# First version of a hand-synchronised two-layer LoRA residual kernel with split-float32r matmuls and statically scheduled engine queues

A Trainium2 kernel in raw Bass, reviewed for correctness before it was run.

## The reference

~~~python
import numpy as np
import jax
import jax.numpy as jnp
def _softmax(x, axis=-1):
    return jax.nn.softmax(x, axis=axis)
def _gelu(x):
    return jax.nn.gelu(x, approximate=True)
def _silu(x):
    return jax.nn.silu(x)
def _sigmoid(x):
    return jax.nn.sigmoid(x)
def _layernorm(x, axis=-1, eps=1e-05):
    m = jnp.mean(x, axis=axis, keepdims=True)
    v = jnp.var(x, axis=axis, keepdims=True)
    return (x - m) / jnp.sqrt(v + eps)
def _scatter_add(tgt, idx, src, axis=0):
    return tgt.at[idx].add(src)
def _segment_sum(src, seg, n):
    return jax.ops.segment_sum(src, seg, n)
kernel_name = 'mk_cond_resid_d2_seqx_r4_ffe75e'
def setup_inputs(seed: int=0):
    np.random.seed(seed)
    _w = jnp.asarray
    def _rec_inputs():
        import jax
        import jax.numpy as jnp
        _rk = jax.random.key(seed)
        x = -0.000125 + 0.9999 * jax.random.normal(jax.random.fold_in(_rk, 1), (8, 256, 1024), jnp.float32)
        _lenS = 256 - jax.random.randint(jax.random.fold_in(_rk, 7), (8,), 0, max(1, 256 // 4) + 1, jnp.int32)
        _lenS2 = 256 - jax.random.randint(jax.random.fold_in(_rk, 8), (8,), 0, max(1, 256 // 4) + 1, jnp.int32)
        itok_B_0_2 = jax.random.randint(jax.random.fold_in(_rk, 11), (8,), 0, 3, jnp.int32)
        itok_B_0_23 = jax.random.randint(jax.random.fold_in(_rk, 12), (8,), 0, 24, jnp.int32)
        return (x, itok_B_0_2, itok_B_0_23)
    x, itok_B_0_2, itok_B_0_23 = _rec_inputs()
    def _L0_cond_setup():
        import jax, jax.numpy as jnp
        import numpy as np
        B, S, D_IN, D_OUT = (4, 512, 1024, 1024)
        R, NUM_LABELERS = (32, 5)
        LORA_SCALING = 16 / 32
        key = jax.random.key(seed)
        k1, k2, k3, k4, k5 = jax.random.split(key, 5)
        x = jax.random.normal(k1, (B, S, D_IN), dtype=jnp.float32)
        labeler_index = jax.random.randint(k2, (B,), 0, NUM_LABELERS, dtype=jnp.int64)
        W = jax.random.normal(k3, (D_OUT, D_IN), dtype=jnp.float32) * 0.02
        lora_A = jax.random.normal(k4, (NUM_LABELERS, D_IN, R), dtype=jnp.float32) * 0.02
        lora_B_w = jax.random.normal(k5, (D_OUT, R), dtype=jnp.float32) * 0.02
        return {'x': x, 'labeler_index': labeler_index, 'W': W, 'lora_A': lora_A, 'lora_B_w': lora_B_w}
    _L0_cond_all = _L0_cond_setup()
    _L0_cond_in = {k: v for k, v in _L0_cond_all.items() if k in ('W', 'lora_A', 'lora_B_w')}
    del _L0_cond_all
    def _L1_cond_setup():
        import jax, jax.numpy as jnp
        import numpy as np
        R = 16
        ALPHA = 32
        SCALING = ALPHA / R
        SLOTS = 32
        IN_F = 1024
        OUT_F = 1024
        B, T = (8, 256)
        key = jax.random.key(seed)
        k1, k2, k3, k4, k5, k6 = jax.random.split(key, 6)
        x = jax.random.normal(k1, (B, T, IN_F), dtype=jnp.float32)
        adapter_mapping = jax.random.randint(k2, (B,), 0, SLOTS, dtype=jnp.int32)
        W = jax.random.normal(k3, (OUT_F, IN_F), dtype=jnp.float32) * 0.02
        b = jax.random.normal(k4, (OUT_F,), dtype=jnp.float32) * 0.02
        lora_As = jax.random.normal(k5, (SLOTS, IN_F, R), dtype=jnp.float32) * 0.02
        lora_Bs = jax.random.normal(k6, (SLOTS, R, OUT_F), dtype=jnp.float32) * 0.02
        return {'x': x, 'adapter_mapping': adapter_mapping, 'W': W, 'b': b, 'lora_As': lora_As, 'lora_Bs': lora_Bs}
    _L1_cond_all = _L1_cond_setup()
    _L1_cond_in = {k: v for k, v in _L1_cond_all.items() if k in ('W', 'b', 'lora_As', 'lora_Bs')}
    del _L1_cond_all
    return {'x': x, 'itok_B_0_2': itok_B_0_2, 'itok_B_0_23': itok_B_0_23, 'L0_cond_W': _L0_cond_in['W'], 'L0_cond_lora_A': _L0_cond_in['lora_A'], 'L0_cond_lora_B_w': _L0_cond_in['lora_B_w'], 'L1_cond_W': _L1_cond_in['W'], 'L1_cond_b': _L1_cond_in['b'], 'L1_cond_lora_As': _L1_cond_in['lora_As'], 'L1_cond_lora_Bs': _L1_cond_in['lora_Bs']}
def reference(x, itok_B_0_2, itok_B_0_23, L0_cond_W, L0_cond_lora_A, L0_cond_lora_B_w, L1_cond_W, L1_cond_b, L1_cond_lora_As, L1_cond_lora_Bs):
    import jax
    import jax.numpy as jnp
    def _L0_cond_ref(x, labeler_index, W, lora_A, lora_B_w):
        import jax, jax.numpy as jnp
        import numpy as np
        B, S, D_IN, D_OUT = (4, 512, 1024, 1024)
        R, NUM_LABELERS = (32, 5)
        LORA_SCALING = 16 / 32
        base = jnp.einsum('bsi,oi->bso', x, W)
        labelers_A = lora_A[labeler_index]
        low = jnp.einsum('bsi,bir->bsr', x, labelers_A)
        delta = jnp.einsum('bsr,or->bso', low, lora_B_w) * LORA_SCALING
        return base + delta
    def _L1_cond_ref(x, adapter_mapping, W, b, lora_As, lora_Bs):
        import jax, jax.numpy as jnp
        import numpy as np
        R = 16
        ALPHA = 32
        SCALING = ALPHA / R
        SLOTS = 32
        IN_F = 1024
        OUT_F = 1024
        B, T = (8, 256)
        base_out = jnp.einsum('bti,oi->bto', x, W) + b
        A = lora_As[adapter_mapping]
        Bm = lora_Bs[adapter_mapping]
        lora_h = jnp.einsum('bti,bir->btr', x, A)
        lora_out = jnp.einsum('btr,bro->bto', lora_h, Bm)
        return base_out + lora_out * SCALING
    x = x + _L0_cond_ref(x, itok_B_0_2, L0_cond_W, L0_cond_lora_A, L0_cond_lora_B_w)
    x = x + _L1_cond_ref(x, itok_B_0_23, L1_cond_W, L1_cond_b, L1_cond_lora_As, L1_cond_lora_Bs)
    return x
_drawn_inputs = setup_inputs
def setup_inputs(seed=0):
    import zlib
    import numpy as np
    out = dict(_drawn_inputs(seed))
    spreads = {}
    factors = {'L1_cond_b': 5.047}
    for name, (base, spread) in spreads.items():
        noise = np.random.default_rng([zlib.crc32(name.encode()), seed]).standard_normal(out[name].shape)
        drawn = base * np.exp(spread * noise) if base else spread * noise
        out[name] = jnp.asarray(drawn.astype(out[name].dtype))
    for name, factor in factors.items():
        out[name] = (out[name] * factor).astype(out[name].dtype)
    return out
~~~

## The kernel

A first version; none has passed the check yet.

The kernel computes x + L0(x) and then y + L1(y), each layer being a dense matmul plus a LoRA term selected per batch row, over four chunks of 512 tokens. In the dense products each fp32 operand is split into a float32r high part and a low remainder, and three single-pass matmuls stand in for one fp32 matmul. Weights stay resident in SBUF, and layer 0's output stays on chip as layer 1's input. One Python cost model fixes the order of each engine's queue, and hand-placed semaphores connect the queues.

~~~python
from contextlib import ExitStack
import concourse.bass as bass
from concourse import mybir
ACT = mybir.ActivationFunctionType
ALU = mybir.AluOpType
F32 = mybir.dt.float32
F32R = mybir.dt.float32r
NC = 4
T = 512
NK = 8
NO = 8
R = 32
NB = 7
NR = 4
NZ = 2
SCALE = (16.0 / 32.0, 32.0 / 16.0)
def pe_program():
    prog, pos = [], 0.0
    tile_end, la_end, lt_end, start = {}, {}, {}, {}
    def put(entry, cost):
        nonlocal pos
        prog.append(entry)
        pos += cost
    for ph in range(2 * NC):
        start[ph] = pos
        first = 4 if ph == 0 else 0
        mains = [(o, k) for k in range(NK) for o in range(first)]
        mains += [(o, k) for o in range(first, NO) for k in range(NK)]
        at_a = 11 if ph == 0 else 0
        low = [(k, t) for k in range(NK) for t in range(4)]
        done, waiting, turned, ready = {}, [], None, None
        for i, (o, k) in enumerate(mains):
            for j in range(3):
                put(("mm", ph, o, k, j), 1)
                n = 3 * (i - at_a) + j
                if 0 <= n < 2 * len(low):
                    put(("la", ph, *low[n // 2], n % 2), 0.14)
                    if n == 2 * len(low) - 1:
                        la_end[ph] = pos
                        turned = i + 3
            if i == turned:
                put(("lt", ph), 1)
                lt_end[ph] = pos
                ready = i + 4
            if k == NK - 1:
                waiting.append(o)
            if ready is not None and i >= ready:
                for x in waiting:
                    put(("lb", ph, x), 1)
                    tile_end[ph * NO + x] = pos
                waiting = []
        assert not waiting
    return prog, tile_end, la_end, lt_end, start
def bass_two_lora_layers(nc, x, lab0, lab1, w0, a0, b0, w1, bias, a1, b1, ident, out):
    prog, tile_end, la_end, lt_end, start = pe_program()
    w_d = (w0, w1)
    items = []
    for k in range(NK):
        items += [("x", 0, k), ("w", 0, k, 0)]
        if k == 1:
            items.append(("a", 0))
        if k == 4:
            items += [("b", 0, 0), ("b", 0, 1)]
    items += [("w", 0, k, 1) for k in range(NK)]
    items += [("w", 1, k, h) for h in range(2) for k in range(NK)]
    items = [(3.5 * (n - 2), it) for n, it in enumerate(items)]
    assert items[-1][0] < start[1]
    for c in range(NC):
        s0, s1 = start[2 * c], start[2 * c + 1]
        late = 150 if c == 0 else 90
        items.append((s0 + late, ("a", 2 * c + 1)))
        items += [(s0 + late + 6 + 4 * h, ("b", 2 * c + 1, h)) for h in range(2)]
        if c + 1 < NC:
            items += [(s1 + 20 + 6 * k, ("x", c + 1, k)) for k in range(NK)]
            items.append((s1 + 90, ("a", 2 * c + 2)))
    items.sort(key=lambda e: e[0])
    number = {it: n for n, (_, it) in enumerate(items)}
    ctx = ExitStack()
    with ctx:
        def sb(name, shape, dt):
            return ctx.enter_context(nc.sbuf_tensor(name, shape, dt))
        def sem(name):
            return ctx.enter_context(nc.semaphore(name))
        wh = [sb(f"wh{l}", [128, NK, 1024], F32R) for l in range(2)]
        wl = [sb(f"wl{l}", [128, NK, 1024], F32R) for l in range(2)]
        vh = [sb(f"vh{l}", [128, NK, T], F32R) for l in range(2)]
        vl = [sb(f"vl{l}", [128, NK, T], F32R) for l in range(2)]
        astk = sb("astk", [128, 2 * NK * 2 * R], F32R)
        bstk = [sb(f"bstk{l}", [128, 1024], F32R) for l in range(2)]
        pstk = sb("pstk", [128, T], F32R)
        low = [sb(f"low{l}", [128, 4, 4, R], F32) for l in range(2)]
        lowq = sb("lowq", [128, 4, R], F32)
        raw = [sb(f"raw{i}", [128, 512], F32) for i in range(NR)]
        zt = [sb(f"zt{i}", [128, T], F32) for i in range(NZ)]
        idt = sb("idt", [128, 128], F32)
        bias_t = sb("bias_t", [128, NO], F32)
        ps = [ctx.enter_context(nc.psum_tensor(f"ps{i}", [128, 512], F32)) for i in range(8)]
        pl = ps[7]
        s_raw = [sem(f"s_raw{i}") for i in range(NR)]
        s_con = sem("s_con")
        s_hi = sem("s_hi")
        s_lo = sem("s_lo")
        s_mm = sem("s_mm")
        s_la = sem("s_la")
        s_lt = sem("s_lt")
        s_q = sem("s_q")
        s_l4 = sem("s_l4")
        s_ph = sem("s_ph")
        s_pl = sem("s_pl")
        s_t = sem("s_t")
        s_y = sem("s_y")
        s_yh = sem("s_yh")
        s_ev = sem("s_ev")
        s_z0 = sem("s_z0")
        s_zo = [sem(f"s_zo{i}") for i in range(NZ)]
        def a_view(l):
            w = 2 * R if l == 0 else R
            return astk[:, 0:2 * NK * w].rearrange("p (b k w) -> p b k w", b=2, k=NK)
        def dmas(it):
            return {"x": 1, "w": 1, "a": 2}.get(it[0]) or (4 if it[1] % 2 == 0 else 8)
        landed, total = [], [0] * NR
        for n, (_, it) in enumerate(items):
            total[n % NR] += 16 * dmas(it)
            landed.append(total[n % NR])
        def wait_raw(eng, n):
            eng.wait_ge(s_raw[n % NR], landed[n])
        def raw_a(n, l):
            r = R if l == 0 else R // 2
            return raw[n % NR][:, 0:2 * NK * r].rearrange("p (b k r) -> p b k r", b=2, k=NK)
        def tile_of(ph, o):
            return ph * NO + o
        sp, act, dve = [], [], []
        def load(n, it):
            def emit(eng):
                if n >= NR:
                    eng.wait_ge(s_lo, n - NR + 1)
                slot, done = raw[n % NR], s_raw[n % NR]
                if it[0] == "x":
                    eng.dma_start(slot[:, :], x[it[1], it[2]]).then_inc(done, 16)
                elif it[0] == "w":
                    eng.dma_start(slot[:, :], w_d[it[1]][it[2], it[3]]).then_inc(done, 16)
                elif it[0] == "a":
                    c, l = divmod(it[1], 2)
                    labels, table, top = ((lab0, a0, 4), (lab1, a1, 31))[l]
                    dst = raw_a(n, l)
                    for b in range(2):
                        v = eng.value_load(labels[:, 2 * c + b:2 * c + b + 1], min_val=0, max_val=top)
                        src = table[bass.ds(v, 1)].rearrange("s p f -> (s p) f")
                        eng.dma_start(dst[:, b].rearrange("p k r -> p (k r)"), src).then_inc(done, 16)
                else:
                    c, l = divmod(it[1], 2)
                    h = it[2]
                    if l == 0:
                        for q in range(4):
                            eng.dma_start(slot[q * R:(q + 1) * R, :], b0[h]).then_inc(done, 16)
                        return
                    for b in range(2):
                        v = eng.value_load(lab1[:, 2 * c + b:2 * c + b + 1], min_val=0, max_val=31)
                        src = b1[bass.ds(v, 1), h].rearrange("s r f -> (s r) f")
                        for q in range(4):
                            p = q * R + b * R // 2
                            eng.dma_start(slot[p:p + R // 2, :], src).then_inc(done, 16)
            return emit
        def parts(n, it):
            if it[0] == "x":
                return raw[n % NR][:, :], vh[0][:, it[2], :], vl[0][:, it[2], :], 1.0
            if it[0] == "w":
                o = slice(512 * it[3], 512 * (it[3] + 1))
                return raw[n % NR][:, :], wh[it[1]][:, it[2], o], wl[it[1]][:, it[2], o], 1.0
            l = it[1] % 2
            if it[0] == "a":
                r = R if l == 0 else R // 2
                st = a_view(l).rearrange("p b k w -> p (b k) w")
                return raw_a(n, l).rearrange("p b k r -> p (b k) r"), st[:, :, 0:r], st[:, :, r:2 * r], 1.0
            o = slice(512 * it[2], 512 * (it[2] + 1))
            return raw[n % NR][:, :], bstk[l][:, o], bstk[l][:, o], SCALE[l]
        def high(n, it):
            src, hi, _, scale = parts(n, it)
            def emit(eng):
                wait_raw(eng, n)
                if it[0] == "x" and it[1] > 0:
                    eng.wait_ge(s_ev, tile_of(2 * it[1] - 1, 0))
                if it[0] == "a" and it[1] > 0:
                    eng.wait_ge(s_la, it[1])
                if it[0] == "b" and it[1] > 1:
                    eng.wait_ge(s_mm, tile_of(it[1] - 1, 0))
                eng.activation(hi, src, ACT.Copy, scale=scale).then_inc(s_hi, 1)
            return emit
        def lows(n, it):
            src, hi, lo, scale = parts(n, it)
            def emit(eng):
                eng.wait_ge(s_hi, n + 1)
                if it[0] != "b":
                    eng.tensor_tensor(lo, src, hi.bitcast(F32), ALU.subtract).then_inc(s_lo, 1)
                    return
                for q in (1, 3):
                    rows = slice(q * R, (q + 1) * R)
                    ins = eng.scalar_tensor_tensor(out=lo[rows], in0=src[rows], scalar=scale,
                                                   in1=hi[rows].bitcast(F32), op0=ALU.mult, op1=ALU.subtract)
                ins.then_inc(s_lo, 1)
            return emit
        for n, (p, it) in enumerate(items):
            sp.append((p - 40, load(n, it)))
            act.append((p, high(n, it)))
            dve.append((p + 1.5, lows(n, it)))
        def tokens(c):
            return [(t, t // 2) for t in range(4)]
        def low_view(l):
            w = 2 * R if l == 0 else R
            return pl[:, 0:4 * w].rearrange("p (t w) -> p t w", t=4)
        def copy_q(ph):
            l = ph % 2
            r = R if l == 0 else R // 2
            def emit(eng):
                eng.wait_ge(s_la, ph + 1)
                eng.activation(lowq[:, :, 0:r], low_view(l)[:, :, r:2 * r], ACT.Copy).then_inc(s_q, 1)
            return emit
        def sum_low(ph):
            l = ph % 2
            r = R if l == 0 else R // 2
            def emit(eng):
                eng.wait_ge(s_q, ph + 1)
                if ph == 1:
                    eng.wait_ge(s_z0, 1)
                for b in range(1 if l == 0 else 2):
                    ts = slice(0, 4) if l == 0 else slice(2 * b, 2 * b + 2)
                    for t in range(ts.start, ts.stop):
                        dst = low[l][:, t, :, b * r:(b + 1) * r]
                        pp = low_view(l)[:, t, 0:r].unsqueeze(1).to_broadcast([128, 4, r])
                        qq = lowq[:, t, 0:r].unsqueeze(1).to_broadcast([128, 4, r])
                        ins = eng.tensor_tensor(dst, pp, qq, ALU.add)
                ins.then_inc(s_l4, 1)
            return emit
        def high_p(ph):
            def emit(eng):
                eng.wait_ge(s_lt, ph + 1)
                eng.activation(pstk[:, :], pl[:, :], ACT.Copy).then_inc(s_ph, 1)
            return emit
        def low_p(ph):
            def emit(eng):
                eng.wait_ge(s_ph, ph + 1)
                eng.tensor_tensor(pstk[64:128, :], pl[64:128, :], pstk[64:128, :].bitcast(F32),
                                  ALU.subtract).then_inc(s_pl, 1)
            return emit
        for ph in range(2 * NC):
            act.append((la_end[ph] + 0.5, copy_q(ph)))
            dve.append((la_end[ph] + 2.5, sum_low(ph)))
            act.append((lt_end[ph] + 0.5, high_p(ph)))
            dve.append((lt_end[ph] + 3.5, low_p(ph)))
        def first_add(g):
            ph, o = divmod(g, NO)
            l = ph % 2
            def emit(eng):
                eng.wait_ge(s_mm, g + 1)
                bank = ps[g % NB]
                if l == 0:
                    eng.tensor_tensor(bank[:, :], bank[:, :], vl[0][:, o, :].bitcast(F32),
                                      ALU.add).then_inc(s_t, 1)
                else:
                    if g == NO:
                        eng.wait_ge(s_con, 32)
                    eng.scalar_tensor_tensor(out=bank[:, :], in0=bank[:, :], scalar=bias_t[:, o:o + 1],
                                             in1=vl[1][:, o, :].bitcast(F32), op0=ALU.add,
                                             op1=ALU.add).then_inc(s_t, 1)
            return emit
        def blocks0(g):
            return (g // (2 * NO)) * NO + g % NO
        def second_add(g):
            ph, o = divmod(g, NO)
            n = blocks0(g)
            def emit(eng):
                eng.wait_ge(s_t, g + 1)
                bank = ps[g % NB]
                if ph % 2 == 0:
                    eng.tensor_tensor(bank[:, :], bank[:, :], vh[0][:, o, :].bitcast(F32),
                                      ALU.add).then_inc(s_y, 1)
                else:
                    if n >= NZ:
                        eng.wait_ge(s_zo[n % NZ], 16 * (n // NZ))
                    eng.tensor_tensor(zt[n % NZ][:, :], bank[:, :], vh[1][:, o, :].bitcast(F32),
                                      ALU.add).then_inc(s_ev, 1)
            return emit
        def high_y(g):
            o = g % NO
            def emit(eng):
                eng.wait_ge(s_y, blocks0(g) + 1)
                eng.activation(vh[1][:, o, :], ps[g % NB][:, :], ACT.Copy).then_inc(s_yh, 1)
            return emit
        def low_y(g):
            o = g % NO
            def emit(eng):
                eng.wait_ge(s_yh, blocks0(g) + 1)
                eng.tensor_tensor(vl[1][:, o, :], ps[g % NB][:, :], vh[1][:, o, :].bitcast(F32),
                                  ALU.subtract).then_inc(s_ev, 1)
            return emit
        def store(g):
            n = blocks0(g)
            def emit(eng):
                eng.wait_ge(s_ev, g + 1)
                eng.dma_start(out[g // (2 * NO), g % NO], zt[n % NZ][:, :]).then_inc(s_zo[n % NZ], 16)
            return emit
        free_at = 0.0
        for g in range(2 * NC * NO):
            e = max(tile_end[g], free_at)
            free_at = e + 8
            dve.append((e + 0.5, first_add(g)))
            dve.append((e + 3.5, second_add(g)))
            if (g // NO) % 2 == 0:
                act.append((e + 6.0, high_y(g)))
                dve.append((e + 8.4, low_y(g)))
            else:
                sp.append((e + 7.0, store(g)))
        for queue in (sp, act, dve):
            queue.sort(key=lambda e: e[0])
        with nc.Block() as block:
            @block.sync
            def _(eng):
                for n, (_, emit) in enumerate(sp):
                    if n == 3:
                        eng.dma_start(idt[:, :], ident).then_inc(s_con, 16)
                        eng.dma_start(bias_t[:, :], bias).then_inc(s_con, 16)
                    emit(eng)
                for i in range(NZ):
                    eng.wait_ge(s_zo[i], 16 * (NC * NO // NZ))
            @block.scalar
            def _(eng):
                for _, emit in act:
                    emit(eng)
            @block.vector
            def _(eng):
                eng.memset(low[1][:, :, :, :], 0.0).then_inc(s_z0, 1)
                for _, emit in dve:
                    emit(eng)
            @block.tensor
            def _(eng):
                for entry in prog:
                    kind, ph = entry[0], entry[1]
                    c, l = divmod(ph, 2)
                    if kind == "mm":
                        _, _, o, k, j = entry
                        g = tile_of(ph, o)
                        wn = number["w", l, k, o // 4]
                        if j == 0:
                            if k == 0 and g >= NB:
                                eng.wait_ge(s_ev, g - NB + 1)
                            if c == 0:
                                eng.wait_ge(s_hi, wn + 1)
                            if l == 0:
                                eng.wait_ge(s_hi, number["x", c, k] + 1)
                            else:
                                eng.wait_ge(s_ev, tile_of(ph - 1, k) + 1)
                        elif j == 1 and l == 0:
                            eng.wait_ge(s_lo, number["x", c, k] + 1)
                        elif j == 2 and c == 0:
                            eng.wait_ge(s_lo, wn + 1)
                        w = (wl if j == 2 else wh)[l][:, k, 128 * o:128 * (o + 1)]
                        v = (vl if j == 1 else vh)[l][:, k, :]
                        eng.matmul(ps[g % NB][:, :], w, v, start=(k == 0 and j == 0), stop=False)
                    elif kind == "la":
                        _, _, k, t, j = entry
                        if k == 0 and t == 0 and j == 0:
                            eng.wait_ge(s_lo, number["a", ph] + 1)
                            if ph:
                                eng.wait_ge(s_pl, ph)
                        v = (vh if j == 0 else vl)[l][:, k, 128 * t:128 * (t + 1)]
                        if l == 0:
                            eng.wait_ge(s_lo, number["x", c, k] + 1)
                        ins = eng.matmul(low_view(l)[:, t, :], v, a_view(l)[:, t // 2, k, :],
                                         start=(k == 0 and t == 0 and j == 0), stop=(k == NK - 1 and j == 1),
                                         skip_group_check=True)
                        if k == NK - 1 and t == 3 and j == 1:
                            ins.then_inc(s_la, 1)
                    elif kind == "lt":
                        if ph == 0:
                            eng.wait_ge(s_con, 32)
                        eng.wait_ge(s_l4, ph + 1)
                        for t in range(4):
                            ins = eng.transpose(pl[:, 128 * t:128 * (t + 1)],
                                                low[l][:, t].rearrange("p q r -> p (q r)"), idt[:, :])
                        ins.then_inc(s_lt, 1)
                    else:
                        o = entry[2]
                        eng.wait_ge(s_pl, ph + 1)
                        if l == 1 or c == 0:
                            eng.wait_ge(s_lo, number["b", ph, o // 4] + 1)
                        eng.matmul(ps[tile_of(ph, o) % NB][:, :], bstk[l][:, 128 * o:128 * (o + 1)], pstk[:, :],
                                   start=False, stop=True).then_inc(s_mm, 1)
def kernel(x, itok_B_0_2, itok_B_0_23, L0_cond_W, L0_cond_lora_A, L0_cond_lora_B_w,
           L1_cond_W, L1_cond_b, L1_cond_lora_As, L1_cond_lora_Bs):
    import numpy as np
    import concourse.bacc as bacc
    from concourse.bass_utils import run_bass_kernel_spmd
    def weights(w):
        w = np.asarray(w).reshape(2, 512, NK, 128)
        return np.ascontiguousarray(w.transpose(2, 0, 3, 1))
    def down(a, r):
        a = np.asarray(a)
        n = a.shape[0]
        return np.ascontiguousarray(a.reshape(n, NK, 128, r).transpose(0, 2, 1, 3)).reshape(n, 128, NK * r)
    xs = np.asarray(x).reshape(NC, T, NK, 128)
    lora_b0 = np.asarray(L0_cond_lora_B_w).reshape(2, 512, 32)
    lora_b1 = np.asarray(L1_cond_lora_Bs).reshape(32, 16, 2, 512)
    arrays = {
        "x": np.ascontiguousarray(xs.transpose(0, 2, 3, 1)),
        "lab0": np.ascontiguousarray(itok_B_0_2).reshape(1, 8),
        "lab1": np.ascontiguousarray(itok_B_0_23).reshape(1, 8),
        "w0": weights(L0_cond_W),
        "a0": down(L0_cond_lora_A, 32),
        "b0": np.ascontiguousarray(lora_b0.transpose(0, 2, 1)),
        "w1": weights(L1_cond_W),
        "bias": np.ascontiguousarray(np.asarray(L1_cond_b).reshape(NO, 128).T),
        "a1": down(L1_cond_lora_As, 16),
        "b1": np.ascontiguousarray(lora_b1.transpose(0, 2, 1, 3)),
        "ident": np.eye(128, dtype=np.float32),
    }
    nc = bacc.Bacc("TRN2", target_bir_lowering=False, num_devices=1, dynamic_dma_scratch_size=512)
    args = {n: nc.dram_tensor(f"in_{n}", a.shape, mybir.dt.from_np(a.dtype), kind="ExternalInput").ap()
            for n, a in arrays.items()}
    out = nc.dram_tensor("out_z", (NC, NO, 128, T), F32, kind="ExternalOutput").ap()
    bass_two_lora_layers(nc, **args, out=out)
    r = run_bass_kernel_spmd(nc, [{f"in_{n}": a for n, a in arrays.items()}], core_ids=[0])
    z = np.asarray(r.results[0]["out_z"])
    return np.ascontiguousarray(z.transpose(0, 3, 1, 2)).reshape(8, 256, 1024)
~~~

## The check

The check is the build for the chip, then a run in the instruction-level simulator with its race detector on. The run must end, and the outputs must be finite and agree with the reference within bounds. The ways it can end:

A. it passes
B. a data race: two accesses to the same memory (SBUF, PSUM or DRAM) that nothing orders, a PSUM bank conflict among them
C. a semaphore race: a wait that different increments can meet, or an increment or clear that is not ordered with a wait and can change what the wait sees
D. deadlock or hang: instructions wait on each other for ever, whether the build finds the cycle, the simulator stops, or the run times out
E. NaN or inf turns up in an output or on the way
F. wrong values: finite, but they differ from the reference by more than the check allows
G. a read of memory that was never written or still holds another tile's data, or an access out of bounds
H. the build refuses the kernel: no space, an operand or instruction that the hardware rules do not allow, or a check of the builder such as low-precision accumulation
I. the chip stops the program with an error

## The review, before the run

**SBUF space.** Per partition in bytes: `wh`/`wl` 131072, `vh`/`vl` 65536, `astk` 4096, `bstk` 8192, `pstk` 2048, `low` 4096, `lowq` 512, `raw` 8192, `zt` 4096, `idt` 512, `bias_t` 32. The sum is 228384. The Trainium skill's SBUF page gives 224 KiB (229376). With `dynamic_dma_scratch_size=512`, at most 480 bytes remain. It fits, but barely. PSUM uses exactly eight banks.

**Deadlock.** Queues are sorted by estimated time, so each dependency should point to an earlier time.
- A phase lasts 209.96. In later phases `la` ends at 72.96, `lt` at 84.96 and the tiles at 97.96, 98.96, 99.96, 109.96, 134.96 up to 209.96.
- `sum_low` sits at 75.46, before `lt`. `low_p` sits at 88.46, before the first `lb`.
- The last `low_y` falls 8.4 into the next phase. The k=7 matmul that needs it starts near 24, and the x reload that waits on it is at 20.
- Loads are queued at `p - 40`, earlier than the `lows(n-4)` they wait for, so they could block stores. The last load in an odd phase is queued at 50 and waits for a low at 45.5. Stores start at 105, and the next load is near 260. No cycle results.

**Main banks `ps[g % 7]`.** PE restarts a bank after `eng.wait_ge(s_ev, g - NB + 1)`. `s_ev` rises once per tile on DVE alone. It rises in tile order, because `low_y` at e+8.4 precedes the next `first_add` at e+8.5. ACT's read is covered because `low_y` waits on `s_yh`.

**Bank 7.** The order is `la`, `s_la`, `copy_q`, `s_q`, `sum_low`, `s_l4`, transposes, `s_lt`, `high_p`, `s_ph`, `low_p`, `s_pl`, next `la`. Only the first `la` sets `start`. The PSUM page says this clears the whole bank's bits, so the other three column groups overwrite first and then accumulate.

**Reused SBUF.**
- `raw`: a load waits on `s_lo`, which follows ACT's read through `s_hi`. The `landed` totals match the DMA counts of 1, 2, 4 and 8.
- `astk` waits on `s_la >= ph`. `bstk[1]` waits on `s_mm >= 8(ph-1)`, so phase ph-2 is finished.
- `vh[0]` and `vl[0]` wait on `s_ev >= 8(2c-1)`. `vh[1]` is rewritten only after a later-phase tile finishes on in-order PE.
- `pstk`, `low` and `lowq` are protected through `s_lt` and `s_la`.
- `zt`: `16 * (n // NZ)` covers the store two blocks back. The final wait, 256 per slot, matches 16 stores.

**Same-engine reads.** `second_add` waits on `s_t`. `first_add` reads DVE-written `vl`, ordered through PE (`s_lo` or `s_ev`, then `s_mm`). The memset of `low[1]` is awaited through `s_z0`.

**Layer 1 `la` without its own wait.** At main i the `la` uses k=(3i+j)//8, never beyond the k the mains have already awaited.

**Counts.** `s_hi` and `s_lo` rise once per item in item order, and the two-instruction `b` case increments only on its second instruction. `s_con` is always awaited at 32. Apart from the DMA completion counts, each semaphore has one incrementing engine.

**Layout and algebra.** `bstk` quadrants are hi, lo, hi, lo and `pstk` quadrants are hi, hi, lo, lo, giving all four products. In layer 1, rows `q*32 + b*16` match the zero-filled halves of `low[1]`. Scales 0.5 and 2 are applied in both hi and lo. Input and output transposes invert correctly.

**Uninitialised reads.** All raw rows used by `b` are written, and `a` reads only the columns it loads. The transposes fill all 512 columns before `high_p`.

**Operands.** Each DVE instruction has at most one PSUM input, which is why `lowq` exists. Paired SBUF inputs start in the same quadrant. Matmul inputs are written as float32r, and the transposes are pure fp32.

**Least trusted.** Build acceptance: the margin of at most 480 bytes, and `value_load` reading `labels` directly from DRAM, with the loaded value feeding the DMA address. The kernel alone cannot settle these. The ordering argument closes everywhere it was traced.

A 0.73, B 0.04, C 0.02, D 0.03, E 0.01, F 0.04, G 0.02, H 0.10, I 0.01
Forecast: A.

## The result

The version passed the check.

## Why

One run is shown, and no variant with a wait left out, so the slips below are traced and not run.

**Main banks.** Seven banks rotate through `ps[g % NB]`. The first matmul of tile g waits with `eng.wait_ge(s_ev, g - NB + 1)`, which is exactly the count after tile g-7 was evacuated. `s_ev` rises once per tile on DVE, in tile order. In even phases the increment sits on `low_y`, which waits on `s_yh`, so ACT's read of the bank is covered too. A wait of `g - NB` would have let PE restart a bank that DVE could still be reading.

**Bank 7.** It holds four column groups of one low-rank product, then the transposes. Only the first `la` of each phase has `start` set: `start=(k == 0 and t == 0 and j == 0)`. The Trainium skill's PSUM page says such a matmul clears the written bits of the whole bank, so groups 1 to 3 overwrite first and accumulate after that. With `start` on every group, group 1's start would clear group 0's bits after its k=0 pair. At k=1 group 0 would then overwrite, and groups 0 to 2 would lose the k=0 term. The chain `s_la`, `s_q`, `s_l4`, `s_lt`, `s_ph`, `s_pl` passes the bank from engine to engine, and `eng.wait_ge(s_pl, ph)` closes it before the next phase.

**Same-engine dependence.** `second_add` reads what `first_add` wrote on the same engine, and waits with `eng.wait_ge(s_t, g + 1)`. The skill's VectorE page says that program order alone does not make such a read safe. `low_y` reads the bank after a trip through `s_y` and `s_yh`.

**Queue order.** Counted from `pe_program`, a phase lasts 209.96. In later phases `la` ends at 72.96, `sum_low` is queued at 75.46, `lt` ends at 84.96, `low_p` is queued at 88.46, and the first `lb` starts at 96.96. These waits all point backwards in the estimate.

The SP loads are the exception. In phase 0 nearly every load waits forward, but no store is queued there. In an odd phase that reloads x, the load for k=7 is queued at 22 and waits for the `lows` of k=3, queued at 39.5. A blocked load holds up everything behind it on SP. The first store of that phase is queued at 104.96, and the last load, queued at 50, waits for `lows` at 45.5. No store that `second_add` needs is therefore caught behind a load that waits on later work. Queueing loads much later, among the stores, would need this argument again.

**Reused operands.** `raw` is refilled only after `eng.wait_ge(s_lo, n - NR + 1)`, and `lows` itself follows ACT through `s_hi`. `astk`, shared by both layers, waits on `s_la`. `bstk[1]` waits on `s_mm` for the end of phase ph-2. The reload of `vh[0]` waits on `s_ev` for every tile of the even phase, so PE and DVE are done with it. The wait `16 * (n // NZ)` covers the store that last read the `zt` slot.

**Arithmetic.** Row quadrants of `bstk` are hi, lo, hi, lo, and those of `pstk` are hi, hi, lo, lo, so one matmul sums all four products. In layer 1, `low[1]` is zeroed once and each batch fills only its own half of r. That keeps one batch's adapter out of the other's tokens. Of its four partial products the main product leaves out low times low.

**Space.** The buffers take 228384 bytes per partition. If `dynamic_dma_scratch_size=512` means bytes per partition, at most 480 of 229376 remain. The build accepted this, and it accepted `value_load` from the label inputs in DRAM.

The pass does not settle which waits are redundant, how far the values lie inside the bounds, or how the result changes with other labels.

## On a chip

The Trainium skill's PSUM page says that two engines on one bank and quadrant at once raise an error and can corrupt data; by the code, semaphores separate every such pair, but no run on a chip is shown. How the chip rounds an ACT Copy into float32r, and hence how exact the three-product split is there, rests on nothing shown. Real timing may stall queues whose order was chosen from the cost estimate; by the code's waits this should cost time rather than correctness.

## The review in hindsight

The forecast of A was right. Two steps decided it. One was following bank 7 through its whole chain back to "next `la`". The other was putting numbers on the queue order, such as "`sum_low` sits at 75.46, before `lt`" and "`low_p` sits at 88.46, before the first `lb`".

The deadlock section has one thin place. It says "each dependency should point to an earlier time", notes that loads break this, and then works out only the last load of an odd phase, whose wait does point backwards (50 against 45.5). In an odd phase that reloads x, the loads that really wait forward are those of x for k=4 to k=7, queued at 4 to 22 against `lows` at 21.5 to 39.5. No store is caught behind them, because the first store comes at 104.96, a number the review had in rounded form ("Stores start at 105"). Its figure for the last load bounds these too, since `s_lo` counts in item order and 45.5 is the latest of the `lows` awaited, but it did not say so. Nor did it mention phase 0, where nearly all the loads from the fifth item on wait forward as well and no store is queued yet.

The largest doubt was build acceptance, at 0.10 for H. It was fairly labelled as something the kernel text alone could not settle.

## What to carry to other kernels

When hand-ordered engine queues come from a cost estimate, write down the estimated time of each waiter and of what it waits for, and look hardest at the entries that wait forward in time. For those, check that nothing queued behind them on the same engine is needed to release them.

When several accumulation groups are open at once in the same PSUM bank and quadrants, check that they use disjoint columns, that only the first matmul issued there starts a group, and that this matmul writes every quadrant the others use, because a start clears the written bits of the whole bank in the quadrants it writes. For rotating buffers, compute the wait count for a concrete tile and check that it names the last reader, not only the last writer.
